# A change to a kernel

A Trainium2 kernel in raw Bass for eight cores. Each change is traced through the code before it is run; then its result is given, and at the end why.

## The kernel

This version passes the check below. Parts that the changes do not touch are left out, as marked.

~~~python
from contextlib import ExitStack
import numpy as np
import concourse.bass as bass
from concourse import mybir
F32 = mybir.dt.float32
F32R = mybir.dt.float32r
BF16 = mybir.dt.bfloat16
U8 = mybir.dt.uint8
I32 = mybir.dt.int32
ACT = mybir.ActivationFunctionType
ALU = mybir.AluOpType
AX = mybir.AxisListType
CORES = 8
P = 128
SQ, SK, D = 256, 512, 128
QT, KT = SQ // P, SK // P
H0, DK = 16, 8
SIDE = 4
# ... lines 19 to 23 left out
GH = H0 // GROUPS
# ... lines 25 to 35 left out
E0, F0 = 8, 512
FC = F0 // P
# ... lines 38 to 40 left out
JOINED = {
    "first": (("X", QT * D), ("ident", P)),
    "keys": (("ctxT", SK), ("wkT", QUADS * P), ("bk", QUADS), ("bklow", QUADS), ("klow", 1)),
    "queries": (("wqT", QUADS * P), ("bq", QUADS), ("bqlow", QUADS), ("qlow", 1)),
    "values": (("CN", KT * D), ("wvT", D), ("bv", 1), ("gx", 1), ("bx", 1)),
    "consts": (("boB", D), ("woT", D), ("sel", SIDE), ("w1c", 3 * TH), ("w2T", TH), ("w3c", P), ("b1c", 1), ("b2c", 1), ("b3c", 1)),
    "late": (("rmsw", 1), ("gwT", E0), ("rank", E0), ("b1t", E0 * FC), ("b2t", D), ("gl", D), ("bl", D), ("gout", D), ("bout", D), ("rw", E1), ("biasB", E1)),
}
LN_EPS, RMS_EPS = 1e-5, 1e-6
# ... lines 50 to 64 left out
    def wait(self, later=0):
        self.eng.wait_ge(self.sem, self.n - later)
    def done(self, ins):
        self.mark(ins)
        self.wait()
# ... lines 70 to 84 left out
def build(nc, dram, out):
    es = ExitStack()
    with es:
# ... lines 88 to 90 left out
        with nc.Block() as block:
# ... lines 92 to 113 left out
            def _(dve):
                st = Steps(dve, s["dve_steps"])
# ... lines 116 to 119 left out
def tensors(nc, es):
    t = {}
    def sb(name, shape, dt=F32):
        a = es.enter_context(nc.sbuf_tensor(name, shape, dt))
        t[name] = a
# ... lines 125 to 127 left out
        sb(name, [P, sum(n for _, n in parts)])
# ... lines 129 to 132 left out
    t["X"] = t["X"].rearrange("p (t d) -> p t d", t=QT)
    t["CN"] = t["CN"].rearrange("p (t d) -> p t d", t=KT)
# ... lines 135 to 137 left out
    t["b2t"] = t["b2t"][0:E0, :]
    t["bqs"] = t["queries"][:, QUADS * P:QUADS * P + 2 * QUADS]
    sb("Xn", [P, QT, D])
    sb("XnT", [P, SQ])
    two("XnTp", [P, SQ], F32R)
    sb("stats", [P, QT, 6])
    sb("mv", [P, QT, 2])
    sb("ystats", [P, QT, 6])
    sb("ymv", [P, QT, 2])
# ... lines 147 to 153 stand in the diff
    t["OT0"] = t["front"][:, 0:QUADS * SQ].rearrange("p (k q) -> p k q", k=QUADS)
    t["masked"] = t["front"][:, 0:NK1].rearrange("p (a k) -> p a k", a=2)
    t["OT"] = [t["front"][:, NK1 + i * SQ:NK1 + (i + 1) * SQ] for i in range(2)]
    for n in ("ksum", "qsum"):
        sb(n, [P, QUADS])
    sb("Q1", [P, QUADS, SQ], F32R)
    sb("K1", [P, QUADS, SK], F32R)
    sb("V0", [P, KT, H0, WIDE])
    sb("prodsel", [P, H0])
    sb("e1all", [P, 4 * QT * SK])
    t["e1"] = [t["e1all"][:, i * QT * SK:(i + 1) * QT * SK].rearrange("p (q k) -> p q k", q=QT) for i in range(NE1ST)]
    t["hT"] = [t["e1all"][:, i * SQ:(i + 1) * SQ] for i in range(2 * FC)]
    t["eA"] = [t["e1all"][:, i * NK1:(i + 1) * NK1].rearrange("p (a k) -> p a k", a=2) for i in range(2)]
    after = 2 * FC * SQ
# ... lines 168 to 170 left out
    sb("e2all", [P, 3 * KT * SQ])
# ... lines 172 to 186 left out
    sb("W1p0", [P, E0, F0], F32R)
    sb("W1p1", [P, E0, F0], F32R)
    t["W1p"] = [t["W1p0"], t["W1p1"]]
    sb("W2", [P, E0, FC, D])
    sb("W1raw", [P, E0, F0])
    n = KT * SQ
    room = [t["e2all"][:, i * n:(i + 1) * n] for i in range(3)]
    room += [t["W2"][:, e:e + 2, :, :].rearrange("p e c d -> p (e c d)") for e in (E0 // 2, E0 // 2 + 2)]
# ... lines 195 to 198 left out
    t["e2"] = [a.rearrange("p (j q) -> p j q", j=KT) for a in room]
    w2flat = t["W2"][:, :, :, :].rearrange("p e c d -> p (e c d)")
    t["eT"] = [a[:, 0:KJ * 2 * SQ].rearrange("p (j h q) -> p j h q", j=KJ, h=2) for a in (t["e2all"], w2flat)]
    two("gwp", [P, E0], F32R)
    for n in ("L", "ex", "base", "key", "k1", "k2", "G"):
        sb(n, [P, QT, E0])
    for n in ("mx", "den", "kmx"):
        sb(n, [P, QT])
    sb("cstats", [P, KT, 6])
    sb("cmv", [P, KT, 2])
    sb("cr1", [P, KT])
    sb("crstd", [P, KT])
# ... lines 211 to 230 left out
    t["QB"], t["Klow"] = (t["W1p"][0][:, :, :].rearrange("p e f -> p (e f)")[:, behind + i * (IC - 1) * SQ:behind + (i + 1) * (IC - 1) * SQ]
                          .rearrange("p (c q) -> p c q", c=IC - 1) for i in range(2))
    low = t["W1p"][1][:, :, :].rearrange("p e f -> p (e f)")
    t["Qlow"] = [low[:, behind + i * (IC - 1) * SQ:behind + (i + 1) * (IC - 1) * SQ].rearrange("p (c q) -> p c q", c=IC - 1) for i in range(2)]
    t["Klowc"] = t["e2all"][:, 0:(IC - 1) * SK].bitcast(F32R).rearrange("p (c k) -> p c k", c=IC - 1)
    up = [w[:, :, :].rearrange("p e f -> p (e f)") for w in t["W1p"]]
    t["upp"] = [[w[:, i * NE1 * D:(i + 1) * NE1 * D] for w in up] for i in range(2)]
    return t
def semaphores(nc, es):
# ... lines 240 to 257 stand in the diff
def load_first(sp, nc, t, s, dram):
    sp.dma_start(t["first"][:, :], dram["first"]).then_inc(s["first_loaded"], 16)
    sp.dma_start(t["values"][:, :], dram["values"]).then_inc(s["values_loaded"], 16)
    sp.dma_start(t["consts"][:, :], dram["consts"]).then_inc(s["consts_loaded"], 16)
    sp.dma_start(t["wqkvraw"], dram["wqkv"]).then_inc(s["wqkv_loaded"], 16)
def load_weights(sp, nc, t, s, dram):
    sp.dma_start(t["maskB"][:, :], dram["mask"].to_broadcast([P, SK // 4])).then_inc(s["mask_loaded"], 16)
    for h in range(2):
        e = slice(h * E0 // 2, (h + 1) * E0 // 2)
        sp.dma_start(t["W1raw"][:, e, :], dram["eW1"][:, e, :]).then_inc((s["up0a_loaded"], s["up0b_loaded"])[h], 16)
    sp.dma_start(t["late"][:, :], dram["late"]).then_inc(s["late_loaded"], 16)
    sp.dma_start(t["W2"][:, 0:E0 // 2, :, :], dram["eW2"][:, 0:E0 // 2, :, :]).then_inc(s["down0a_loaded"], 16)
# ... lines 270 to 274 left out
    sp.wait_ge(s["w1_split"], E0)
# ... lines 276 to 278 left out
    sp.dma_start(t["W2"][:, E0 // 2:E0, :, :], dram["eW2"][:, E0 // 2:E0, :, :]).then_inc(s["down0b_loaded"], 16)
# ... lines 280 to 288 left out
def move_pairs(sp, t, s):
# ... lines 290 to 295 left out
    for pairs, jobs, done in ((slice(1, 2), 2, s["pair1_moved"]), (slice(2, IC), 4, s["pairs_moved"])):
        sp.wait_ge(s["job_dve"], jobs)
# ... lines 298 to 305 left out
def store(sp, nc, t, s, out):
    sp.wait_ge(s["z_added"], NE1)
    sp.dma_start(out.rearrange("(t p) d -> p t d", p=P), t["X"][:, :, :]).then_inc(s["stored"], 16)
    sp.wait_ge(s["stored"], 16)
def root_scale(pool, st, nc, t, var, r1, out, eps, done):
    st.done(nc.gpsimd.tensor_scalar(r1, var, eps, None, ALU.add))
    nc.gpsimd.tensor_tensor(out, r1, t["mhalf"][:, 0:r1.shape[1]], ALU.pow).then_inc(done, 1)
    pool.wait_ge(done, 1)
def router_exps(pool, nc, t, shifted, done):
    pool.wait_ge(shifted, 1)
    nc.gpsimd.tensor_tensor(t["ex"][:, :, :], t["base"][:, :, :], t["ex"][:, :, :], ALU.pow).then_inc(done, 1)
    pool.wait_ge(done, 1)
def split_weights(pool, st, nc, raw, high, low):
    st.done(nc.gpsimd.tensor_copy(high, raw))
    return nc.gpsimd.tensor_tensor(low, raw, high.bitcast(F32), ALU.subtract)
# ... lines 321 to 332 stand in the diff
        pool.wait_ge(s["k_whole"], k)
        nc.gpsimd.tensor_tensor(t["K1"][:, k, :], t["Kf"], t["Kh"][:, k, :].bitcast(F32), ALU.subtract).then_inc(s["k_ready"], 1)
        pool.wait_ge(s["k_ready"], k + 1)
        pool.wait_ge(s["q_whole"], k)
        nc.gpsimd.tensor_tensor(t["Q1"][:, k, :], t["Qf"], t["Qh"][:, k, :].bitcast(F32), ALU.subtract).then_inc(s["q_ready"], 1)
        pool.wait_ge(s["q_ready"], k + 1)
    low_parts(1)
    pool.wait_ge(s["ct_out"], 1)
    split_weights(pool, st, nc, t["LT"][:, 0:SK], t["LTp"][0][:, 0:SK], t["LTp"][1][:, 0:SK]).then_inc(s["lv_ready"], 1)
# ... lines 342 to 349 left out
    pool.wait_ge(s["wqkv_split"], 2)
    low_parts(3)
    pool.wait_ge(s["features"], 1)
    split_weights(pool, st, nc, t["wkvraw"][:, k], t["wkvp"][0][:, k], t["wkvp"][1][:, k]).then_inc(s["wqkv_split"], 1)
    pool.wait_ge(s["wqkv_split"], 3)
    for e in range(E0):
        pool.wait_ge(s["up0a_loaded"] if e < E0 // 2 else s["up0b_loaded"], 16)
        if e == E0 - 1:
# ... lines 358 to 367 stand in the diff
    for i in range(2):
        last = ((i + 1) * NE1 * D - 1) // F0
# ... lines 370 to 384 stand in the diff
            dve.wait_ge(*last_ready)
        st.mark(nc.vector.bn_stats(stats[:, i, :], src[:, i, :]))
    for i in range(tiles):
        st.wait(later=tiles - 1 - i)
        ins = nc.vector.bn_aggr(mv[:, i, :], stats[:, i, :])
    ins.then_inc(done, 1)
def normed(dve, nc, t, out, src, mv, rstd, tiles, scales, done):
    dve.wait_ge(scales, 1)
    for i in range(tiles):
        ins = nc.vector.tensor_scalar(out[:, i, :], src[:, i, :], mv[:, i, 0:1], rstd[:, i:i + 1], ALU.subtract, ALU.mult)
    ins.then_inc(done, 1)
def attention0_tensor(pe, nc, t, s):
    ps = t["ps"]
    def keys(k):
# ... lines 399 to 402 left out
        nc.tensor.matmul(ps[:, K_BANK[k], :], t["wkT"][:, k * P:(k + 1) * P], t["ctxT"], start=True, stop=True).then_inc(s["k_mm"], 1)
    def queries(k):
        if k == 0:
            pe.wait_ge(s["queries_loaded"], 16)
            pe.wait_ge(s["xt_ready"], 1)
        if k >= 2:
            pe.wait_ge(s["k_whole"], k - 1)
        nc.tensor.matmul(ps[:, Q_BANK[k], 0:SQ], t["wqT"][:, k * P:(k + 1) * P], t["XnT"][:, :], start=True, stop=True).then_inc(s["q_mm"], 1)
    def values0():
        pe.wait_ge(s["values_loaded"], 16)
        pe.wait_ge(s["q_whole"], 1)
        for j in range(KT):
            mm = nc.tensor.matmul(ps[:, 5, j * P:(j + 1) * P], t["ctxT"][:, j * P:(j + 1) * P], t["wvT"], start=True, stop=True)
        mm.then_inc(s["v_mm"], 1)
    def context_transpose():
        pe.wait_ge(s["cn_ready"], 1)
        for j in range(KT):
            mm = nc.tensor.transpose(ps[:, 6, j * P:(j + 1) * P], t["CN"][:, j, :], t["ident"])
        mm.then_inc(s["ct_mm"], 1)
    def score1(h):
        base, quad = WIDE * (h % SIDE), h // SIDE
        if h % SIDE == 0:
            pe.wait_ge(s["k_ready"], quad + 1)
            pe.wait_ge(s["q_ready"], quad + 1)
# ... lines 427 to 432 left out
    def maxima_transpose(i):
        pe.wait_ge(s["s1_min"], (i + 1) * GH)
        pe.wait_ge(s["q_whole"], QUADS - 1)
# ... lines 436 to 456 left out
    def score2_free(g):
# ... lines 458 to 460 left out
        before = [x for x in range(g) if s2_banks(x)[0] == b]
        if before:
            pe.wait_ge(s["e2_ready"], before[-1] + 1)
        else:
            pe.wait_ge(s["e1_ready"], H0 if b < 4 else 1)
            pe.wait_ge(s["v_out"], 1)
# ... lines 467 to 471 left out
    def score2(g):
        score2_free(g)
        for j in range(KT):
            mm = score2_tile(g, j)
        mm.then_inc(s["s2_mm"], 1)
    def score2_pair(g):
        score2_free(g)
        score2_free(g + 1)
        for j in range(KT):
            for x in (g, g + 1):
                mm = score2_tile(x, j)
                if j == KT - 1:
                    mm.then_inc(s["s2_mm"], 1)
    def values(k, tiles=range(KT)):
        if tiles[0] == 0:
            pe.wait_ge(s["e2_ready"], SIDE * (k + 1))
            if k == 0:
                pe.wait_ge(s["v_out"], 1)
                pe.wait_ge(s["k_whole"], QUADS - 1)
# ... lines 491 to 494 left out
        for j in tiles:
            for g in range(SIDE):
                h = SIDE * k + g
                mm = nc.tensor.matmul(ps[g * WIDE:(g + 1) * WIDE, values0_bank(k), 0:SQ], t["V0"][:, j, h, :], t["e2"][h % NE2][:, j, :],
                                      start=(j == 0), stop=(j == KT - 1))
        if tiles[-1] == KT - 1:
# ... lines 501 to 519 left out
    pe.wait_ge(s["zeros_set"], 1)
# ... lines 521 to 523 left out
    pe.wait_ge(s["xn_ready"], 1)
    for i in range(QT):
        mm = nc.tensor.transpose(ps[:, 2, i * P:(i + 1) * P], t["Xn"][:, i, :], t["ident"])
    mm.then_inc(s["xt_mm"], 1)
# ... lines 528 to 562 left out
    values(0, range(1, KT))
    score2(g + 3)
    for k in range(1, QUADS - 1):
# ... lines 566 to 573 left out
        values(k, range(1, KT))
# ... lines 575 to 589 left out
    mm.then_inc(s["wo0_mm"], 1)
    keys1(2)
    keys1(3)
NV1 = 2
def context_values1(pe, nc, t, s, j):
    if j == 0:
        pe.wait_ge(s["lv_ready"], 1)
        pe.wait_ge(s["wqkv_split"], 1)
    product(nc, t["ps"][:, v1_bank(j), :], lambda p: t["LTp"][p][:, j * P:(j + 1) * P],
# ... lines 599 to 606 stand in the diff
    act.dma_start(t["queries"][:, :], dram["queries"]).then_inc(s["queries_loaded"], 16)
    def high_keys(k):
        act.wait_ge(s["k_mm"], k + 1)
        nc.scalar.activation(t["Kh"][:, k, :], ps[:, K_BANK[k], :], ACT.Identity, scale=t["klow"],
                             bias=t["bklow"][:, k:k + 1]).then_inc(s["k_high"], 1)
        if k:
            if k > 1:
                act.wait_ge(s["k_ready"], k)
            nc.scalar.activation(t["Kf"], ps[:, K_BANK[k], :], ACT.Identity, bias=t["bk"][:, k:k + 1],
                                 accum_out=t["ksum"][:, k:k + 1]).then_inc(s["k_whole"], 1)
    def high_queries(k):
        act.wait_ge(s["q_mm"], k + 1)
        nc.scalar.activation(t["Qh"][:, k, :], ps[:, Q_BANK[k], 0:SQ], ACT.Identity, scale=t["qlow"],
                             bias=t["bqlow"][:, k:k + 1]).then_inc(s["q_high"], 1)
        if k:
            if k > 1:
# ... lines 623 to 630 stand in the diff
    high_keys(0)
    act.wait_ge(s["bq_ready"], 1)
    high_queries(0)
    def exps1(h):
        act.wait_ge(s["s1_min"], h + 1)
        if h >= NE1ST:
            act.wait_ge(s["e1_used"], h - NE1ST + 1)
        for q in range(QT):
            a = nc.scalar.activation(t["e1"][h % NE1ST][:, q, :], ps[:, 2 * (h % 2) + q, :], ACT.Exp, scale=-1.0,
                                     bias=t["minv"][h // GH][:, h % SIDE, h % GH // SIDE, q:q + 1])
        a.then_inc(s["e1_ready"], 1)
    def exps2(g):
# ... lines 643 to 649 left out
        if g == NE2 - 1:
            act.wait_ge(s["w1_split"], E0)
# ... lines 652 to 654 left out
        nc.scalar.activation(t["e2"][g % NE2][:, :, :].rearrange("p j q -> p (j q)"),
                             ps[:, b:b + 2, :].rearrange("p a b -> p (a b)"), ACT.Exp,
                             scale=t["tscale"][:, c:c + 1]).then_inc(s["e2_ready"], 1)
# ... lines 658 to 660 left out
    def temperature(i):
        act.wait_ge(s["m1_mm"], i + 1)
        nc.scalar.activation(t["h1"][:, :], ps[0:TH, 7, P:P + GH], ACT.Gelu, bias=t["b1c"][:, :]).then_inc(s["g1"], 1)
        act.wait_ge(s["m2_mm"], i + 1)
        nc.scalar.activation(t["h2"][:, :], ps[0:TH, 7, P + 32:P + 32 + GH], ACT.Gelu, bias=t["b2c"][:, :]).then_inc(s["g2"], 1)
    def inverse(i):
        act.wait_ge(s["logt_ready"], i + 1)
        nc.scalar.activation(t["invt"][:, :], t["logt"][:, :], ACT.Exp, scale=-1.0).then_inc(s["invt_ready"], 1)
# ... lines 669 to 671 left out
    for h in range(H0):
        exps1(h)
# ... lines 674 to 678 left out
        if h == V_STEP:
            act.wait_ge(s["v0_set"], 1)
            act.wait_ge(s["v_mm"], 1)
            nc.scalar.copy(t["V0"][:, :, :, 0:DK], ps[:, 5, :].rearrange("p (j h d) -> p j h d", j=KT, h=H0)).then_inc(s["v_out"], 1)
        if h == CT_STEP:
            act.wait_ge(s["values_loaded"], 16)
            act.wait_ge(s["ct_mm"], 1)
            nc.scalar.activation(t["LT"][:, 0:SK], ps[:, 6, :], ACT.Identity, scale=t["gx"], bias=t["bx"]).then_inc(s["ct_out"], 1)
        if h == GH + 1:
            maxima_rows(0)
        if h == GH + 2:
            temperature(0)
        if h == LAG + 1:
            inverse(0)
        if h > LAG:
# ... lines 694 to 711 stand in the diff
    def keys0():
        dve.wait_ge(s["k_high"], 1)
        nc.vector.scalar_tensor_tensor(t["K1"][:, 0, :], ps[:, K_BANK[0], :], t["bk"][:, 0:1], t["Kh"][:, 0, :].bitcast(F32),
                                       ALU.add, ALU.subtract, t["ksum"][:, 0:1]).then_inc(s["k_ready"], 1)
    def queries0():
        dve.wait_ge(s["q_high"], 1)
        nc.vector.scalar_tensor_tensor(t["Q1"][:, 0, :], ps[:, Q_BANK[0], 0:SQ], t["bq"][:, 0:1], t["Qh"][:, 0, :].bitcast(F32),
                                       ALU.add, ALU.subtract, t["qsum"][:, 0:1]).then_inc(s["q_ready"], 1)
    nc.vector.memset(t["zeros"][:, :], 0.0).then_inc(s["zeros_set"], 1)
# ... lines 721 to 727 stand in the diff
    token_stats(dve, st, nc, t["CN"], t["cstats"], t["cmv"], KT, s["c_stats"])
    keys0()
    dve.wait_ge(s["bq_ready"], 1)
    queries0()
    dve.wait_ge(s["c_stats"], 1)
    normed(dve, nc, t, t["CN"], t["CN"], t["cmv"], t["crstd"], KT, s["c_scales"], s["cn_ready"])
    def constants():
        dve.wait_ge(s["consts_loaded"], 16)
        dve.wait_ge(s["xn_ready"], 1)
        st.mark(nc.vector.tensor_tensor(t["X"][:, :, :], t["X"][:, :, :],
                                        t["boB"].rearrange("p (a d) -> p a d", a=1).to_broadcast([P, QT, D]), ALU.add))
        for f, c in enumerate((-1.0 / (SQ * SK), -1.0 / SQ, 1.0 / (SQ * (SK - 1.0) * (SK / 2) ** 2))):
            st.mark(nc.vector.tensor_scalar(t["w1c"][:, f, :], t["w1c"][:, f, :], c, None, ALU.mult))
    def features():
        dve.wait_ge(s["k_ready"], QUADS)
        dve.wait_ge(s["q_ready"], QUADS)
        st.done(nc.vector.tensor_tensor(t["ksum"][:, :], t["ksum"][:, :], t["qsum"][:, :], ALU.mult))
        for i in range(GROUPS):
            ins = nc.vector.tensor_tensor(
                t["prodsel"][:, i * GH:(i + 1) * GH].rearrange("p (g k) -> p g k", g=SIDE),
                t["sel"].rearrange("p (g a) -> p g a", a=1).to_broadcast([P, SIDE, GQ]),
                t["ksum"][:, i * GQ:(i + 1) * GQ].rearrange("p (a k) -> p a k", a=1).to_broadcast([P, SIDE, GQ]), ALU.mult)
        ins.then_inc(s["features"], 1)
    def row_min(h):
        dve.wait_ge(s["s1_mm"], h + 1)
        nc.vector.tensor_reduce(t["minv"][h // GH][:, h % SIDE, h % GH // SIDE, :], ps[:, 2 * (h % 2):2 * (h % 2) + QT, :], AX.X,
                                ALU.min).then_inc(s["s1_min"], 1)
    def variances(i):
# ... lines 756 to 758 left out
        st.mark(nc.vector.tensor_tensor(m, b[:, :, 1], b[:, :, 4], ALU.add))
        st.mark(nc.vector.tensor_tensor(d, b[:, :, 1], b[:, :, 4], ALU.subtract))
        st.mark(nc.vector.tensor_tensor(m2, b[:, :, 2], b[:, :, 5], ALU.add))
        st.wait()
        st.mark(nc.vector.tensor_tensor(dd, d, d, ALU.mult))
        st.mark(nc.vector.reciprocal(r, m))
        st.wait()
        st.mark(nc.vector.scalar_tensor_tensor(v, dd, SK / 4.0, m2, ALU.mult, ALU.add))
        st.mark(nc.vector.tensor_tensor(r2, r, r, ALU.mult))
        st.wait()
        nc.vector.tensor_tensor(t["fvar"][i][:, :], v, r2, ALU.mult).then_inc(s["f_ready"], 1)
    def temperature_log(i):
        dve.wait_ge(s["m3_mm"], i + 1)
        st.done(nc.vector.tensor_scalar(t["logt"][:, :], ps[:, 7, P + 64:P + 64 + GH], t["b3c"][:, :], LOG_T_MIN, ALU.add, ALU.max))
        nc.vector.tensor_scalar(t["logt"][:, :], t["logt"][:, :], LOG_T_MAX, None, ALU.min).then_inc(s["logt_ready"], 1)
    def temperature_scale(i):
        dve.wait_ge(s["invt_ready"], i + 1)
        nc.vector.tensor_scalar(t["tscale"][:, i * GH:(i + 1) * GH], t["invt"][:, :], -0.5 / C0, None,
                                ALU.mult).then_inc(s["t_ready"], 1)
# ... lines 778 to 811 left out
    st.done(nc.vector.reciprocal(t["rz"][:, :, :], o[:, :, :, DK]))
    for q in range(QT):
        ins = nc.vector.tensor_tensor(t["On"][:, q, :].rearrange("p (h d) -> p h d", h=H0), o[:, q, :, 0:DK],
                                      t["rz"][:, q, :].rearrange("p (h a) -> p h a", a=1).to_broadcast([P, H0, DK]), ALU.mult)
    ins.then_inc(s["on_ready"], 1)
    dve.wait_ge(s["wo0_mm"], 1)
    nc.vector.tensor_tensor(t["X"][:, :, :], t["X"][:, :, :], ps[:, 2:2 + QT, 0:P],
                            ALU.add).then_inc(s["x1_ready"], 1)
def experts0_tensor(pe, nc, t, s):
    ps = t["ps"]
    keep_busy(nc, t, 5, 6)
    pe.wait_ge(s["xn1_ready"], 1)
    for i in range(QT):
        mm = nc.tensor.transpose(ps[:, 7, i * P:(i + 1) * P], t["Xn"][:, i, :], t["ident"][:, :])
    mm.then_inc(s["xt1_mm"], 1)
    keep_busy(nc, t, 2, 6)
    pe.wait_ge(s["xt1_high"], 1)
    pe.wait_ge(s["k1_low"], 2)
    def low():
        pe.wait_ge(s["xt1_low"], 1)
    def up(e):
        pe.wait_ge(s["w1_split"], e + 1)
        if e >= 2:
            pe.wait_ge(s["h_out"], (e - 1) * FC)
        for f in range(FC):
            mm = product(nc, ps[:, 2 * (e % 2) + f // 2, (f % 2) * SQ:(f % 2 + 1) * SQ], lambda p: t["W1p"][p][:, e, f * P:(f + 1) * P],
                         lambda p: t["XnTp"][p][:, :], low if e == 0 and f == 0 else None)
            if f % 2:
                mm.then_inc(s["h_mm"], 1)
    def down(e):
        pe.wait_ge(s["down0a_loaded"] if e < E0 // 2 else s["down0b_loaded"], 16)
        pe.wait_ge(s["h_out"], (e + 1) * FC)
# ... lines 844 to 847 left out
        for i in range(QT):
            for f in range(FC):
                mm = nc.tensor.matmul(ps[:, 4 + e % 2, i * P:(i + 1) * P], t["hT"][(e % 2) * FC + f][:, i * P:(i + 1) * P],
                                      t["W2"][:, e, f, :], start=(f == 0), stop=(f == FC - 1))
        mm.then_inc(s["y_mm"], 1)
    up(0)
    pe.wait_ge(s["gw_split"], 1)
    for i in range(QT):
        mm = product(nc, ps[:, 6, i * E0:(i + 1) * E0], lambda p: t["XnTp"][p][:, i * P:(i + 1) * P], lambda p: t["gwp"][p][:, :])
    mm.then_inc(s["l0_mm"], 1)
    for e in range(E0):
        if e + 1 < E0:
            up(e + 1)
        if e == 2:
            pe.wait_ge(s["gates0"], 1)
            for i in range(QT):
                mm = nc.tensor.transpose(ps[0:E0, 7, i * P:(i + 1) * P], t["G"][:, i, :], t["ident"][:, :])
            mm.then_inc(s["gt_mm"], 1)
        if e == 3:
            pe.wait_ge(s["gt_out"], 1)
            for i in range(QT):
                mm = nc.tensor.matmul(ps[:, 6, i * P:(i + 1) * P], t["GT"][:, i * P:(i + 1) * P], t["b2t"][:, :], start=True, stop=True)
            mm.then_inc(s["bias_mm"], 1)
# ... lines 871 to 877 stand in the diff
    for e in range(E0):
        for f in range(FC):
            act.wait_ge(s["h_mm"], (e * FC + f) // 2 + 1)
            if f == 0 and e >= 2:
                act.wait_ge(s["y_mm"], e - 1)
            nc.scalar.activation(t["hT"][(e % 2) * FC + f], ps[:, 2 * (e % 2) + f // 2, (f % 2) * SQ:(f % 2 + 1) * SQ],
                                 ACT.Silu, bias=t["b1t"][:, e * FC + f:e * FC + f + 1]).then_inc(s["h_out"], 1)
        if e == 2:
            act.wait_ge(s["gt_mm"], 1)
            nc.scalar.copy(t["GT"][:, :], ps[0:E0, 7, 0:SQ]).then_inc(s["gt_out"], 1)
def over_experts(a):
    return a[:, :].rearrange("p (t a) -> p t a", a=1).to_broadcast([P, QT, E0])
def over_tiles(a):
    return a[:, :].rearrange("p (a e) -> p a e", a=1).to_broadcast([P, QT, E0])
def first_of_max(st, nc, t, dst, src):
    st.done(nc.vector.tensor_reduce(t["mx"][:, :], src[:, :, :], AX.X, ALU.max))
    st.done(nc.vector.tensor_tensor(t["key"][:, :, :], src[:, :, :], over_experts(t["mx"]), ALU.is_equal))
    st.done(nc.vector.tensor_tensor(t["key"][:, :, :], t["key"][:, :, :], over_tiles(t["rank"]), ALU.mult))
    st.done(nc.vector.tensor_reduce(t["kmx"][:, :], t["key"][:, :, :], AX.X, ALU.max))
    st.done(nc.vector.tensor_tensor(dst[:, :, :], t["key"][:, :, :], over_experts(t["kmx"]), ALU.is_equal))
def router_weights(dve, st, nc, w, wp, done):
    st.done(nc.vector.tensor_copy(wp[0][:, :], w[:, :]))
    nc.vector.tensor_tensor(wp[1][:, :], w[:, :], wp[0][:, :].bitcast(F32), ALU.subtract).then_inc(done, 1)
def experts0_vector(dve, st, nc, t, s):
    ps = t["ps"]
    dve.wait_ge(s["x1_ready"], 1)
    token_stats(dve, st, nc, t["X"], t["stats"], t["mv"], QT, s["x1_stats"])
    def low_keys1(m):
        dve.wait_ge(s["k1_high"], m + 1)
# ... lines 907 to 915 stand in the diff
    nc.vector.scalar_tensor_tensor(t["XnTp"][1][:, :], ps[:, 7, 0:SQ], t["rmsw"][:, :], t["XnTp"][0][:, :].bitcast(F32), ALU.mult,
                                   ALU.subtract).then_inc(s["xt1_low"], 1)
    low_keys1(3)
    router_weights(dve, st, nc, t["gwT"], t["gwp"], s["gw_split"])
    router_weights(dve, st, nc, t["rw"], t["rwp"], s["rw_split"])
    dve.wait_ge(s["l0_mm"], 1)
    st.done(nc.vector.tensor_copy(t["L"][:, :, :].rearrange("p t e -> p (t e)"), ps[:, 6, 0:QT * E0]))
    first_of_max(st, nc, t, t["k1"], t["L"])
    nc.vector.tensor_tensor(t["ex"][:, :, :], t["L"][:, :, :], over_experts(t["mx"]), ALU.subtract).then_inc(s["shifted0"], 1)
    dve.wait_ge(s["exps0"], 1)
    st.done(nc.vector.tensor_reduce(t["den"][:, :], t["ex"][:, :, :], AX.X, ALU.add))
    st.done(nc.vector.reciprocal(t["den"][:, :], t["den"][:, :]))
    nc.vector.tensor_tensor(t["G"][:, :, :], t["k1"][:, :, :], over_experts(t["den"]), ALU.mult).then_inc(s["gates0"], 1)
    dve.wait_ge(s["gates0"], 1)
    for e in range(E0):
        dve.wait_ge(s["y_mm"], e + 1)
        for i in range(QT):
# ... lines 933 to 936 left out
            ins = nc.vector.scalar_tensor_tensor(t["X"][:, i, :], ps[:, 4 + e % 2, i * P:(i + 1) * P], t["G"][:, i, e:e + 1],
                                                 t["X"][:, i, :], ALU.mult, ALU.add)
# ... lines 939 to 941 left out
        if e == 3:
            dve.wait_ge(s["bias_mm"], 1)
            st.wait()
            dve.wait_ge(s["y_added"], e + 1)
            st.done(nc.vector.tensor_tensor(t["X"][:, :, :], t["X"][:, :, :], ps[:, 6, 0:SQ].rearrange("p (t d) -> p t d", t=QT), ALU.add))
        if e == 3:
# ... lines 948 to 950 left out
            nc.vector.tensor_scalar(masked[:, 0:SK], t["maskB"][:, :].bitcast(U8), 0.0, MASKED, ALU.is_equal, ALU.mult).then_inc(s["masked_ready"], 1)
# ... lines 952 to 969 left out
def attention1_tensor(pe, nc, t, s):
    ps = t["ps"]
    pe.wait_ge(s["h_out"], E0 * FC)
    for j in range(NV1, KT):
        context_values1(pe, nc, t, s, j)
    keep_busy(nc, t, 8, 0)
    pe.wait_ge(s["xn2_ready"], 1)
    for i in range(QT):
        mm = nc.tensor.transpose(ps[:, 7, i * P:(i + 1) * P], t["Xn"][:, i, :], t["ident"][:, :])
    mm.then_inc(s["lat_mm"], 1)
    keep_busy(nc, t, 2, 0)
    pe.wait_ge(s["wqkv_split"], 3)
    pe.wait_ge(s["lat_high"], 1)
    def low():
        pe.wait_ge(s["lat_low"], 1)
    def job(n):
        kind, m, bank = JOBS[n]
        if kind == "V":
            pe.wait_ge(s["job_act"], n)
            pe.wait_ge(s["job_dve"], n)
# ... lines 990 to 999 left out
        mm.then_inc(s["job_mm"], 1)
    def low_keys():
        pe.wait_ge(s["job_dve"], 2)
    def score(u):
        h, q = u // QT, u % QT
        r = slice(64 * (h % 2), 64 * (h % 2) + DH)
        if u == 0:
            pe.wait_ge(s["job_act"], 2)
            pe.wait_ge(s["job_dve"], 1)
        if u == 1:
            pe.wait_ge(s["v1_out"], KT)
        if u >= 2:
            pe.wait_ge(s["s_min"], u - 1)
# ... lines 1013 to 1028 left out
        mm.then_inc(s["s_mm"], 1)
    def transposes(u):
        pe.wait_ge(s["e_ready"], u + 1)
        if u:
            pe.wait_ge(s["et_dve"], u)
            pe.wait_ge(s["et_act"], u)
        else:
            pe.wait_ge(s["qlow_ready"], 1)
        for j in range(KJ):
            mm = nc.tensor.transpose(ps[:, 4 + j // 3, (j % 3) * P:(j % 3 + 1) * P], t["eA"][u % 2][:, j // 3, (j % 3) * P:(j % 3 + 1) * P],
                                     t["ident"][:, :])
            if j % 3 == 2:
                mm.then_inc(s["et_mm"], 1)
    def values(c, part):
        if part == 0:
            pe.wait_ge(s["et_dve"], 4 * (c + 1))
            pe.wait_ge(s["et_act"], 4 * (c + 1))
            if c == 0:
                pe.wait_ge(s["job_act"], len(JOBS))
                pe.wait_ge(s["job_dve"], len(JOBS))
            if c == IC - 1:
                pe.wait_ge(s["s_min"], UNITS)
            elif c:
                pe.wait_ge(s["y_added1"], c)
# ... lines 1053 to 1057 left out
        if part == 2:
            mm.then_inc(s["pv1_mm"], 1)
    def project(c):
        if c == 0:
            pe.wait_ge(s["wod_loaded"], 16)
        pe.wait_ge(s["ot_out"], c + 1)
        for r in range(2):
# ... lines 1065 to 1067 left out
            mm.then_inc(s["wo1_mm"], 1)
# ... lines 1069 to 1079 left out
        if u == VALUES_UNIT:
            job(EARLY + 1)
        if u >= 4 and u % 4 and u < UNITS - 1:
            values(u // 4 - 1, u % 4 - 1)
        if u >= 8 and u % 4 == 0:
            project(u // 4 - 2)
    project(IC - 2)
    for part in range(3):
        values(IC - 1, part)
# ... lines 1089 to 1098 stand in the diff
        kind, m, bank = JOBS[n]
        act.wait_ge(s["job_mm"], n + 1)
        if kind == "V":
            ins = nc.scalar.copy(t["V1"][:, KT, :, :], ps[:, bank, :].rearrange("p (h d) -> p h d", h=H1))
        else:
            src, high, _ = job_view(t, n)
            ins = nc.scalar.activation(high, src, ACT.Copy, scale=-1.0 / DH if kind == "Q" else 1.0)
        ins.then_inc(s["job_act"], 1)
    def exps(u):
        act.wait_ge(s["s_min"], u + 1)
        e = t["eA"][u % 2]
        nc.scalar.activation(e, e, ACT.Exp, scale=-1.0, bias=t["mn"][:, u % 2:u % 2 + 1],
                             accum_out=t["den1"][:, u:u + 1]).then_inc(s["e_ready"], 1)
    def output_copy(c):
        act.wait_ge(s["pv1_mm"], c + 1)
        if c >= 2:
            act.wait_ge(s["wo1_mm"], 2 * (c - 1))
        nc.scalar.copy(t["OT"][c % 2], ps[:, values1_bank(c), 0:SQ]).then_inc(s["ot_out"], 1)
# ... lines 1117 to 1122 left out
    for u in range(UNITS):
        c, r, q = u // 4, u // QT % 2, u % QT
        if u >= 8 and u % 4 == 0:
            output_copy(c - 2)
        if u == UNITS - 1:
            output_copy(IC - 2)
        act.wait_ge(s["et_mm"], 2 * u + 2)
        if c >= 2:
            act.wait_ge(s["pv1_mm"], c - 1)
        nc.scalar.copy(t["eT"][c % 2][:, 3:6, r, q * P:(q + 1) * P], ps[:, 5, 0:3 * P].rearrange("p (j q) -> p j q", q=P)).then_inc(s["et_act"], 1)
        if u + 2 < UNITS:
# ... lines 1134 to 1140 stand in the diff
    token_stats(dve, st, nc, t["X"], t["stats"], t["mv"], QT, s["x2_stats"], last_ready=(s["y_added"], E0))
    dve.wait_ge(s["x2_stats"], 1)
# ... lines 1143 to 1149 stand in the diff
    dve.wait_ge(s["lat_high"], 1)
    nc.vector.tensor_tensor(t["LTp"][1][:, SK:NK1], ps[:, 7, 0:SQ], t["LTp"][0][:, SK:NK1].bitcast(F32), ALU.subtract).then_inc(s["lat_low"], 1)
    def job(n):
        kind, m, bank = JOBS[n]
        if kind == "V":
            dve.wait_ge(s["job_mm"], n + 1)
            ins = nc.vector.tensor_copy(t["V1"][:, KT + 1, :, :], ps[:, bank + 1, :].rearrange("p (h d) -> p h d", h=H1))
        else:
            dve.wait_ge(s["job_act"], n + 1)
            src, high, low = job_view(t, n)
            if kind == "Q" and m == 0:
                ins = nc.vector.scalar_tensor_tensor(low[:, 0, :], src[:, 0, :], -1.0 / DH, high[:, 0, :].bitcast(F32), ALU.mult, ALU.subtract)
# ... lines 1162 to 1168 left out
        ins.then_inc(s["job_dve"], 1)
    def low_queries(src, high, pairs, places):
        for r in range(2):
            half = own_half(r)
            ins = nc.vector.scalar_tensor_tensor(t["Qlow"][r][half, places, :], src[half, pairs, :], -1.0 / DH,
                                                 high[half, pairs, :].bitcast(F32), ALU.mult, ALU.subtract)
# ... lines 1175 to 1178 left out
    def row_min(u):
        dve.wait_ge(s["s_mm"], u + 1)
        if u >= 2:
            dve.wait_ge(s["et_mm"], 2 * (u - 1))
        nc.vector.tensor_tensor_reduce(t["eA"][u % 2], ps[:, 2 * (u % 2):2 * (u % 2) + 2, 0:HALFK], t["masked"], 1.0, 3e38, ALU.add,
                                       ALU.min, t["mn"][:, u % 2:u % 2 + 1]).then_inc(s["s_min"], 1)
    def inverse_sums(c):
        dve.wait_ge(s["e_ready"], 4 * (c + 1))
        st.done(nc.vector.reciprocal(t["rz1"][:, 4 * c:4 * c + 4], t["den1"][:, 4 * c:4 * c + 4]))
    def add_heads(c):
        for r in range(2):
            dve.wait_ge(s["wo1_mm"], 2 * c + r + 1)
            for q in range(QT):
                u = 4 * c + r * QT + q
                part, scale = ps[:, project_bank(c) + r, (QT + q) * P:(QT + q + 1) * P], t["rz1"][:, u:u + 1]
                if u < QT:
                    ins = nc.vector.tensor_scalar(t["y"][:, q, :], part, scale, None, ALU.mult)
                else:
                    if r == 0 and q:
                        dve.wait_ge(s["y_added1"], c)
                    else:
                        st.wait(later=r)
                    ins = nc.vector.scalar_tensor_tensor(t["y"][:, q, :], part, scale, t["y"][:, q, :], ALU.mult, ALU.add)
                if r and q:
                    ins.then_inc(s["y_added1"], 1)
# ... lines 1204 to 1214 left out
    for u in range(UNITS):
        c, r, q = u // 4, u // QT % 2, u % QT
        dve.wait_ge(s["et_mm"], 2 * u + 1)
        if c >= 2:
            dve.wait_ge(s["pv1_mm"], c - 1)
        nc.vector.tensor_copy(t["eT"][c % 2][:, 0:3, r, q * P:(q + 1) * P], ps[:, 4, 0:3 * P].rearrange("p (j q) -> p j q", q=P)).then_inc(s["et_dve"], 1)
# ... lines 1221 to 1227 left out
        if u == UNITS - 2:
            st.done(nc.vector.tensor_tensor(t["X"][:, :, :], t["X"][:, :, :],
                                            t["bout"][:, :].rearrange("p (a d) -> p a d", a=1).to_broadcast([P, QT, D]), ALU.add))
            inverse_sums(IC - 2)
    inverse_sums(IC - 1)
    for c in range(IC - 2, IC):
        add_heads(c)
    st.wait()
    token_stats(dve, st, nc, t["y"], t["ystats"], t["ymv"], QT, s["y_stats"], last_ready=(s["y_added1"], IC))
    dve.wait_ge(s["y_stats"], 1)
# ... lines 1238 to 1244 stand in the diff
            st.mark(ins)
    ins.then_inc(s["x3_ready"], 1)
PLACE = [E1, *range(E1)]
NHID = 3
DOWN1_BANKS = (3, 4, 5, 7)
def down1_bank(e):
    return DOWN1_BANKS[e % len(DOWN1_BANKS)]
def up1(t, i, p, e):
    return t["upp"][i][p][:, PLACE[e] * D:(PLACE[e] + 1) * D]
def experts1_tensor(pe, nc, t, s):
    ps = t["ps"]
    keep_busy(nc, t, 26, 3)
    pe.wait_ge(s["xn3_ready"], 1)
    for i in range(QT):
        mm = nc.tensor.transpose(ps[:, 7, i * P:(i + 1) * P], t["Xn"][:, i, :], t["ident"][:, :])
    mm.then_inc(s["xt3_mm"], 1)
# ... lines 1261 to 1263 left out
    pe.wait_ge(s["rw_split"], 1)
    pe.wait_ge(s["xt3_high"], 1)
    def router():
        pe.wait_ge(s["xt3_low"], 1)
        for i in range(QT):
            mm = product(nc, ps[:, 6, i * E1:(i + 1) * E1], lambda p: t["XnTp"][p][:, i * P:(i + 1) * P], lambda p: t["rwp"][p][:, :])
        mm.then_inc(s["l1_mm"], 1)
# ... lines 1271 to 1281 left out
        for i in range(QT):
            mm = nc.tensor.matmul(ps[:, down1_bank(e), i * P:(i + 1) * P], t["hid"][e % NHID][:, i * P:(i + 1) * P], t["wd"][:, PLACE[e], :],
                                  start=True, stop=True)
        mm.then_inc(s["z_mm"], 1)
    up(0)
    up(1)
    for e in range(NE1):
        if e + 2 < NE1:
            up(e + 2)
# ... lines 1291 to 1301 stand in the diff
            act.wait_ge(s["hid_ready"], e - NHID + 1)
        nc.scalar.activation(t["hid"][NHID + e % NHID], ps[:, e % NHID, 0:SQ], ACT.Silu).then_inc(s["silu"], 1)
def experts1_vector(dve, st, nc, t, s):
    ps = t["ps"]
# ... lines 1306 to 1312 stand in the diff
        dve.wait_ge(s["silu"], e + 1)
        if e >= NHID:
            dve.wait_ge(s["z_mm"], e - NHID + 1)
        nc.vector.tensor_tensor(t["hid"][e % NHID], t["hid"][NHID + e % NHID], ps[:, e % NHID, SQ:2 * SQ], ALU.mult).then_inc(s["hid_ready"], 1)
    def add(e):
        dve.wait_ge(s["z_mm"], e + 1)
        if e == 0:
            ins = nc.vector.tensor_tensor(t["X"][:, :, :], t["X"][:, :, :], ps[:, down1_bank(0), 0:SQ].rearrange("p (t d) -> p t d", t=QT), ALU.add)
        else:
            for i in range(QT):
# ... lines 1323 to 1326 left out
                ins = nc.vector.scalar_tensor_tensor(t["X"][:, i, :], ps[:, down1_bank(e), i * P:(i + 1) * P], t["G"][:, i, e - 1:e],
                                                     t["X"][:, i, :], ALU.mult, ALU.add)
# ... lines 1329 to 1331 left out
    dve.wait_ge(s["l1_mm"], 1)
    logits = ps[:, 6, 0:QT * E1].rearrange("p (t e) -> p t e", t=QT)
    st.done(nc.vector.tensor_reduce(t["mx"][:, :], logits, AX.X, ALU.max))
    nc.vector.tensor_tensor(t["ex"][:, :, :], logits, over_experts(t["mx"]), ALU.subtract).then_inc(s["shifted1"], 1)
    dve.wait_ge(s["exps1"], 1)
    st.done(nc.vector.tensor_reduce(t["den"][:, :], t["ex"][:, :, :], AX.X, ALU.add))
    st.done(nc.vector.reciprocal(t["den"][:, :], t["den"][:, :]))
    st.done(nc.vector.tensor_tensor(t["ex"][:, :, :], t["ex"][:, :, :], over_experts(t["den"]), ALU.mult))
    st.done(nc.vector.tensor_tensor(t["L"][:, :, :], t["ex"][:, :, :], over_tiles(t["biasB"]), ALU.add))
    first_of_max(st, nc, t, t["k1"], t["L"])
    hidden(0)
    st.done(nc.vector.scalar_tensor_tensor(t["L"][:, :, :], t["k1"][:, :, :], -3e38, t["L"][:, :, :], ALU.mult, ALU.add))
    first_of_max(st, nc, t, t["k2"], t["L"])
    hidden(1)
    st.done(nc.vector.tensor_tensor(t["k1"][:, :, :], t["k1"][:, :, :], t["k2"][:, :, :], ALU.add))
    st.done(nc.vector.tensor_tensor(t["G"][:, :, :], t["k1"][:, :, :], t["ex"][:, :, :], ALU.mult))
    for e in range(NE1):
        if e + 2 < NE1:
            hidden(e + 2)
        add(e)
def kernel(**inputs):
# ... lines 1353 to 1380 left out
    pieces = {
# ... lines 1382 to 1389 left out
        "rmsw": col("L0_ffn_rms_w"), "gwT": v["L0_ffn_gate_w"].T, "rank": rows(np.arange(E0, 0, -1, dtype=np.float32)),
        "b1t": v["L0_ffn_b1"].reshape(E0 * FC, P).T, "b2t": v["L0_ffn_b2"],
# ... lines 1392 to 1403 left out
    shared = {
# ... lines 1405 to 1407 left out
        "eW2": w(v["L0_ffn_W2"].reshape(E0, FC, P, D).transpose(2, 0, 1, 3)),
# ... lines 1409 to 1412 left out
    for b in range(CORES):
        own = {"X": tiles(v["x"][b]), "CN": tiles(v["ctx_1024"][b]), "ctxT": v["ctx_1024"][b].T}
# ... lines 1415 to 1425 left out
~~~

## The check

Each version is built for the chip and then run in the instruction-level simulator with its race detector on. The run must end, and the outputs must be finite and agree with the reference within bounds. A version can fail by a data race, a semaphore race, a deadlock, NaN or inf, wrong values, a read of memory that it has not written, or a refusal by the build. The simulator fills memory that was never written with NaN and refuses most reads of bytes that still belong to an earlier tile.

## Change 1, to the kernel above

~~~diff
--- before.py
+++ after.py
@@ -147,7 +147,8 @@
     for n in ("rstd", "r1", "yr1", "yrstd"):
         sb(n, [P, QT])
     sb("mhalf", [P, KT])
-    sb("unused", [P, 1])
+    sb("unused", [P, 16])
+    sb("eps", [P, 2])
     sb("zeros", [P, 512], BF16)
     sb("front", [P, NK1 + 2 * SQ])
     t["GT"] = t["front"][0:E0, NK1 + SQ:NK1 + 2 * SQ]
@@ -240,18 +241,18 @@
     names = """
     first_loaded keys_loaded queries_loaded values_loaded consts_loaded late_loaded wqkv_loaded mask_loaded
     up0a_loaded up0b_loaded down0a_loaded down0b_loaded up1_loaded wod_loaded
-    dve_steps pool_steps v0_set zeros_set
-    x_stats x_scales xn_ready xt_mm xt_ready k_mm k_high k_ready q_mm q_high q_ready v_mm v_out bq_ready k_whole q_whole
+    dve_steps pool_steps v0_set zeros_set eps_set
+    x_stats x_root x_scale xn_ready xt_mm xt_ready k_mm k_high k_ready q_mm q_high q_ready v_mm v_out bq_ready k_whole q_whole
     c_stats c_scales cn_ready ct_mm ct_out lv_ready
     s1_mm s1_min e1_ready e1_used max_mm max_out max_rows0 max_rows1 f_ready features m1_mm g1 m2_mm g2 m3_mm
     logt_ready invt_ready t_ready s2_mm e2_ready pv_mm ot0_out ot0_mm on_ready on_mm on_out wo0_mm x1_ready
     v1_mm v1_out k1_mm k1_high k1_low masked_ready wqkv_split
-    x1_stats x1_scales xn1_ready xt1_mm xt1_high xt1_low gw_split l0_mm shifted0 exps0 gates0 gt_mm gt_out bias_mm
+    x1_stats x1_root x1_scale xn1_ready xt1_mm xt1_high xt1_low gw_split l0_mm shifted0 exps0 gates0 gt_mm gt_out bias_mm
     w1_split h_mm h_out y_mm y_added x2_ready
     kc_moved pair1_moved pairs_moved qlow_zeroed qlow_ready
-    x2_stats x2_scales xn2_ready lat_mm lat_high lat_low job_mm job_act job_dve
-    s_mm s_min e_ready et_mm et_dve et_act pv1_mm ot_out wo1_mm y_added1 y_stats y_scales x3_ready
-    x3_stats x3_scales xn3_ready xt3_mm xt3_high xt3_low rw_split l1_mm shifted1 exps1
+    x2_stats x2_root x2_scale xn2_ready lat_mm lat_high lat_low job_mm job_act job_dve
+    s_mm s_min e_ready et_mm et_dve et_act pv1_mm ot_out wo1_mm y_added1 y_stats y_root y_scale x3_ready
+    x3_stats x3_root x3_scale xn3_ready xt3_mm xt3_high xt3_low rw_split l1_mm shifted1 exps1
     up1_split u_mm silu hid_ready z_mm z_added stored
     """.split()
     return {n: es.enter_context(nc.semaphore(n)) for n in names}
@@ -321,12 +322,13 @@
 def gpsimd_program(pool, nc, t, s, dram):
     st = Steps(pool, s["pool_steps"])
     st.done(nc.gpsimd.memset(t["mhalf"][:, :], -0.5))
+    st.done(nc.gpsimd.memset(t["eps"][:, 0:1], LN_EPS))
+    nc.gpsimd.memset(t["eps"][:, 1:2], RMS_EPS * LN_EPS).then_inc(s["eps_set"], 1)
+    pool.wait_ge(s["eps_set"], 1)
     st.done(nc.gpsimd.memset(t["base"][:, :, :], E))
     st.done(nc.gpsimd.memset(t["V0"][:, :, :, DK:WIDE], 0.0))
     nc.gpsimd.memset(t["V0"][:, :, :, DK:DK + 1], 1.0).then_inc(s["v0_set"], 1)
     pool.wait_ge(s["v0_set"], 1)
-    pool.wait_ge(s["x_stats"], 1)
-    root_scale(pool, st, nc, t, t["mv"][:, :, 1], t["r1"][:, :], t["rstd"][:, :], LN_EPS, s["x_scales"])
     pool.wait_ge(s["c_stats"], 1)
     root_scale(pool, st, nc, t, t["cmv"][:, :, 1], t["cr1"][:, :], t["crstd"][:, :], LN_EPS, s["c_scales"])
     def low_parts(k):
@@ -358,10 +360,6 @@
             pool.wait_ge(s["f_ready"], GROUPS)
         split_weights(pool, st, nc, t["W1raw"][:, e, :], t["W1p"][0][:, e, :], t["W1p"][1][:, e, :]).then_inc(s["w1_split"], 1)
         pool.wait_ge(s["w1_split"], e + 1)
-    pool.wait_ge(s["x1_stats"], 1)
-    st.done(nc.gpsimd.tensor_scalar(t["r1"][:, :], t["mv"][:, :, 1], 1.0 + RMS_EPS, RMS_EPS * LN_EPS, ALU.mult, ALU.add))
-    nc.gpsimd.tensor_tensor(t["rstd"][:, :], t["r1"][:, :], t["mhalf"][:, 0:QT], ALU.pow).then_inc(s["x1_scales"], 1)
-    pool.wait_ge(s["x1_scales"], 1)
     router_exps(pool, nc, t, s["shifted0"], s["exps0"])
     pool.wait_ge(s["gates0"], 1)
     pool.wait_ge(s["up1_loaded"], 16)
@@ -370,15 +368,9 @@
         pool.wait_ge(s["h_mm"], (last + 1) * FC // 2)
         split_weights(pool, st, nc, t["up_raw"][i], t["upp"][i][0], t["upp"][i][1]).then_inc(s["up1_split"], 1)
         pool.wait_ge(s["up1_split"], i + 1)
-    pool.wait_ge(s["x2_stats"], 1)
-    root_scale(pool, st, nc, t, t["mv"][:, :, 1], t["r1"][:, :], t["rstd"][:, :], LN_EPS, s["x2_scales"])
     for i in range(2):
         nc.gpsimd.memset(t["Qlow"][i][other_half(i), :, :].bitcast(F32), 0.0).then_inc(s["qlow_zeroed"], 1)
     pool.wait_ge(s["qlow_zeroed"], 2)
-    pool.wait_ge(s["y_stats"], 1)
-    root_scale(pool, st, nc, t, t["ymv"][:, :, 1], t["yr1"][:, :], t["yrstd"][:, :], LN_EPS, s["y_scales"])
-    pool.wait_ge(s["x3_stats"], 1)
-    root_scale(pool, st, nc, t, t["mv"][:, :, 1], t["r1"][:, :], t["rstd"][:, :], LN_EPS, s["x3_scales"])
 def token_stats(dve, st, nc, src, stats, mv, tiles, done, last_ready=None):
     for i in range(tiles):
         if last_ready and i == tiles - 1:
@@ -599,8 +591,14 @@
             lambda p: t["wkvp"][p][:, INNER:2 * INNER]).then_inc(s["v1_mm"], 1)
 def v1_bank(j):
     return 7 if j < NV1 else j
-def load_table(nc, t, function):
-    nc.scalar.activation(t["unused"][:, :], t["mhalf"][:, 0:1], function)
+def load_table(nc, t, function, n):
+    nc.scalar.activation(t["unused"][:, n:n + 1], t["eps"][:, 0:1], function)
+def root(act, nc, t, out, var, stats, done, scale=1.0, eps=0):
+    act.wait_ge(stats, 1)
+    nc.scalar.activation(out[:, :], var, ACT.Sqrt, scale=scale, bias=t["eps"][:, eps:eps + 1]).then_inc(done, 1)
+def inverse_root(dve, nc, out, r, rooted, done):
+    dve.wait_ge(rooted, 1)
+    nc.vector.reciprocal(out[:, :], r[:, :]).then_inc(done, 1)
 def attention0_scalar(act, nc, t, s, dram):
     ps = t["ps"]
     act.dma_start(t["keys"][:, :], dram["keys"]).then_inc(s["keys_loaded"], 16)
@@ -623,8 +621,10 @@
                 act.wait_ge(s["q_ready"], k)
             nc.scalar.activation(t["Qf"], ps[:, Q_BANK[k], 0:SQ], ACT.Identity, bias=t["bq"][:, k:k + 1],
                                  accum_out=t["qsum"][:, k:k + 1]).then_inc(s["q_whole"], 1)
-    act.wait_ge(s["pool_steps"], 1)
-    load_table(nc, t, ACT.Exp)
+    act.wait_ge(s["eps_set"], 1)
+    load_table(nc, t, ACT.Sqrt, 0)
+    root(act, nc, t, t["r1"], t["mv"][:, :, 1], s["x_stats"], s["x_root"])
+    load_table(nc, t, ACT.Exp, 1)
     act.wait_ge(s["xt_mm"], 1)
     nc.scalar.activation(t["XnT"][:, :], ps[:, 2, 0:SQ], ACT.Copy, scale=-C0).then_inc(s["xt_ready"], 1)
     act.wait_ge(s["keys_loaded"], 16)
@@ -694,18 +694,21 @@
             exps2(h - LAG - 1)
         if h == H0 - 1:
             maxima_rows(1)
-    load_table(nc, t, ACT.Gelu)
+    load_table(nc, t, ACT.Gelu, 2)
     temperature(1)
-    load_table(nc, t, ACT.Exp)
+    load_table(nc, t, ACT.Exp, 3)
     for g in range(H0 - LAG - 1, H0):
         exps2(g)
         if g == H0 - LAG:
             inverse(1)
+    load_table(nc, t, ACT.Sqrt, 4)
     high_keys1(0)
     high_keys1(1)
     act.wait_ge(s["on_mm"], 1)
     nc.scalar.copy(t["OnT"][:, :], ps[:, 7, 0:SQ]).then_inc(s["on_out"], 1)
     high_keys1(2)
+    root(act, nc, t, t["r1"], t["mv"][:, :, 1], s["x1_stats"], s["x1_root"], 1.0 + RMS_EPS, 1)
+    load_table(nc, t, ACT.Silu, 5)
     high_keys1(3)
 def attention0_vector(dve, st, nc, t, s):
     ps = t["ps"]
@@ -721,7 +724,8 @@
     dve.wait_ge(s["first_loaded"], 16)
     token_stats(dve, st, nc, t["X"], t["stats"], t["mv"], QT, s["x_stats"])
     dve.wait_ge(s["x_stats"], 1)
-    normed(dve, nc, t, t["Xn"], t["X"], t["mv"], t["rstd"], QT, s["x_scales"], s["xn_ready"])
+    inverse_root(dve, nc, t["rstd"], t["r1"], s["x_root"], s["x_scale"])
+    normed(dve, nc, t, t["Xn"], t["X"], t["mv"], t["rstd"], QT, s["x_scale"], s["xn_ready"])
     dve.wait_ge(s["queries_loaded"], 16)
     nc.vector.tensor_scalar(t["bqs"], t["bqs"], -C0, None, ALU.mult).then_inc(s["bq_ready"], 1)
     dve.wait_ge(s["values_loaded"], 16)
@@ -871,7 +875,6 @@
         down(e)
 def experts0_scalar(act, nc, t, s):
     ps = t["ps"]
-    load_table(nc, t, ACT.Silu)
     act.wait_ge(s["late_loaded"], 16)
     act.wait_ge(s["xt1_mm"], 1)
     nc.scalar.activation(t["XnTp"][0][:, :], ps[:, 7, 0:SQ], ACT.Identity, scale=t["rmsw"][:, :]).then_inc(s["xt1_high"], 1)
@@ -907,9 +910,10 @@
         low = t["Klowc"][:, m - 1, :] if m else t["Kc"][1][:, 0, 0:SK]
         nc.vector.tensor_tensor(low, ps[:, K1_BANK[m], :], t["Kc"][0][:, m, 0:SK].bitcast(F32), ALU.subtract).then_inc(s["k1_low"], 1)
     low_keys1(0)
+    dve.wait_ge(s["x1_stats"], 1)
+    inverse_root(dve, nc, t["rstd"], t["r1"], s["x1_root"], s["x1_scale"])
+    normed(dve, nc, t, t["Xn"], t["X"], t["mv"], t["rstd"], QT, s["x1_scale"], s["xn1_ready"])
     low_keys1(1)
-    dve.wait_ge(s["x1_stats"], 1)
-    normed(dve, nc, t, t["Xn"], t["X"], t["mv"], t["rstd"], QT, s["x1_scales"], s["xn1_ready"])
     low_keys1(2)
     dve.wait_ge(s["late_loaded"], 16)
     dve.wait_ge(s["xt1_high"], 1)
@@ -1089,10 +1093,13 @@
     project(IC - 1)
 def attention1_scalar(act, nc, t, s):
     ps = t["ps"]
-    load_table(nc, t, ACT.Exp)
+    load_table(nc, t, ACT.Sqrt, 6)
     for j in range(NV1, KT):
         act.wait_ge(s["v1_mm"], j + 1)
         nc.scalar.copy(t["V1"][:, j, :, :], ps[:, v1_bank(j), :].rearrange("p (h d) -> p h d", h=H1)).then_inc(s["v1_out"], 1)
+        if j == KT - 2:
+            root(act, nc, t, t["r1"], t["mv"][:, :, 1], s["x2_stats"], s["x2_root"])
+    load_table(nc, t, ACT.Exp, 7)
     act.wait_ge(s["lat_mm"], 1)
     nc.scalar.copy(t["LTp"][0][:, SK:NK1], ps[:, 7, 0:SQ]).then_inc(s["lat_high"], 1)
     def job(n):
@@ -1134,7 +1141,9 @@
             exps(u + 2)
         if u == VALUES_UNIT:
             job(EARLY + 1)
+    load_table(nc, t, ACT.Sqrt, 8)
     output_copy(IC - 1)
+    root(act, nc, t, t["yr1"], t["ymv"][:, :, 1], s["y_stats"], s["y_root"])
 def attention1_vector(dve, st, nc, t, s):
     ps = t["ps"]
     st.wait()
@@ -1143,7 +1152,8 @@
     for i in range(QT):
         st.mark(nc.vector.scalar_tensor_tensor(t["Xn"][:, i, :], t["X"][:, i, :], t["mv"][:, i, 0:1], t["gl"], ALU.subtract, ALU.mult))
     st.wait()
-    dve.wait_ge(s["x2_scales"], 1)
+    inverse_root(dve, nc, t["rstd"], t["r1"], s["x2_root"], s["x2_scale"])
+    dve.wait_ge(s["x2_scale"], 1)
     for i in range(QT):
         ins = nc.vector.scalar_tensor_tensor(t["Xn"][:, i, :], t["Xn"][:, i, :], t["rstd"][:, i:i + 1], t["bl"], ALU.mult, ALU.add)
     ins.then_inc(s["xn2_ready"], 1)
@@ -1238,7 +1248,8 @@
     for q in range(QT):
         st.mark(nc.vector.scalar_tensor_tensor(t["y"][:, q, :], t["y"][:, q, :], t["ymv"][:, q, 0:1], t["gout"], ALU.subtract, ALU.mult))
     st.wait()
-    dve.wait_ge(s["y_scales"], 1)
+    inverse_root(dve, nc, t["yrstd"], t["yr1"], s["y_root"], s["y_scale"])
+    dve.wait_ge(s["y_scale"], 1)
     for q in range(QT):
         ins = nc.vector.scalar_tensor_tensor(t["X"][:, q, :], t["y"][:, q, :], t["yrstd"][:, q:q + 1], t["X"][:, q, :], ALU.mult, ALU.add)
         if q < QT - 1:
@@ -1291,11 +1302,13 @@
         down(e)
 def experts1_scalar(act, nc, t, s):
     ps = t["ps"]
+    root(act, nc, t, t["r1"], t["mv"][:, :, 1], s["x3_stats"], s["x3_root"])
+    load_table(nc, t, ACT.Exp, 9)
     act.wait_ge(s["xt3_mm"], 1)
     nc.scalar.copy(t["XnTp"][0][:, :], ps[:, 7, 0:SQ]).then_inc(s["xt3_high"], 1)
     act.wait_ge(s["shifted1"], 1)
     nc.scalar.activation(t["ex"][:, :, :], t["ex"][:, :, :], ACT.Exp).then_inc(s["exps1"], 1)
-    load_table(nc, t, ACT.Silu)
+    load_table(nc, t, ACT.Silu, 10)
     for e in range(NE1):
         act.wait_ge(s["u_mm"], e + 1)
         if e >= NHID:
@@ -1306,7 +1319,8 @@
     st.wait()
     token_stats(dve, st, nc, t["X"], t["stats"], t["mv"], QT, s["x3_stats"], last_ready=(s["x3_ready"], 1))
     dve.wait_ge(s["x3_stats"], 1)
-    normed(dve, nc, t, t["Xn"], t["X"], t["mv"], t["rstd"], QT, s["x3_scales"], s["xn3_ready"])
+    inverse_root(dve, nc, t["rstd"], t["r1"], s["x3_root"], s["x3_scale"])
+    normed(dve, nc, t, t["Xn"], t["X"], t["mv"], t["rstd"], QT, s["x3_scale"], s["xn3_ready"])
     dve.wait_ge(s["xt3_high"], 1)
     nc.vector.tensor_tensor(t["XnTp"][1][:, :], ps[:, 7, 0:SQ], t["XnTp"][0][:, :].bitcast(F32), ALU.subtract).then_inc(s["xt3_low"], 1)
     def hidden(e):
~~~

### Trace

1. Hunks in order.
- tensors: `unused` grows to [P, 16], `eps` [P, 2] is new.
- semaphores: `eps_set`, five `*_root` and five `*_scale` names, replacing five `*_scales`.
- Pool start: two `eps` memsets; the x root goes. Pool middle: the x1 root goes. Pool end: the x2 wait and root before the `Qlow` memsets go, as do the y and x3 roots after them.
- Helpers: `load_table` takes a column; `root` (ACT Sqrt) and `inverse_root` (DVE reciprocal) are new.
- attention0 scalar: `eps_set` wait, roots for x and x1, table loads 0 to 5.
- DVE: x and x1 use `inverse_root`; `low_keys1(1)` moves behind the x1 `normed`.
- attention1: x2 root at j == KT-2, table loads 6 to 8, y root. experts1: x3 root, loads 9 and 10.

2. New names. Is `eps` written before its readers? Pool runs `st.done(memset(eps[:, 0:1], LN_EPS))`, then the second memset increments `eps_set`. The first was already waited on, so `act.wait_ge(s["eps_set"], 1)` covers both columns. Columns 0 to 10 of `unused` fit in 16, each written once. SBUF grows by 15*4 + 2*4 = 68 bytes per partition before padding. Semaphores grow by six.

3. Numbers. x, x2, y, x3: sqrt(var + 1e-5), then reciprocal, equals the former power of -0.5. x1: scale is 1 + RMS_EPS and bias is column 1, RMS_EPS*LN_EPS = 1e-11, the same expression the Pool evaluated. Bias is a [P, 1] fp32 SBUF operand and output is fp32 SBUF, both legal on ACT. VectorE's reciprocal plus a Sqrt ACTIVATE is the route that the Trainium skill's ScalarE page recommends for Rsqrt.

4. Is the x chain ordered? DVE `x_stats` -> ACT `root` -> `x_root` -> DVE reciprocal -> `x_scale` -> `normed`, which waits on `scales`. ACT reads both tiles' variances, while only the last `bn_aggr` increments; the queue is strict FIFO by the PSUM page, and the increment belongs to the later of the two. `r1` is rewritten for x1 only after `x1_stats`, which DVE issues after waiting on `x_scale`. The old `r1` read has therefore completed.

5. Is `rstd` rewritten under a reader? x1's normed increments `xn1_ready`; PE waits on it and increments `xt1_mm`; ACT then increments `xt1_high`, on which DVE waits before reaching x2. x2 reaches DVE again through `xn2_ready`, `lat_mm`, `lat_high`. Both are closed by semaphores.

6. Does x1 deadlock? ACT runs `high_keys1(2)` before root, so it needs PE's `keys1(2)`. DVE has done only `low_keys1(0)` by then. If `keys1(2)` waited for `k1_low` >= 2, a cycle would exist; its body is left out. PE's later explicit `pe.wait_ge(s["k1_low"], 2)`, after the x1 transposes, would be redundant in that case, so the printed code does not show such a cycle. After normed, DVE runs `low_keys1(1)`, and that wait is met. No printed line closes a cycle.

7. Does x2 deadlock? ACT's loop has j = 2 and 3. At j = 2 it needs `v1_mm` >= 3, which PE gives after `h_out` = 32; `down(7)` precedes that on PE. DVE reaches `x2_stats` through `y_added` = 8. ACT then roots and copies j = 3, while PE waits for `xn2_ready` without needing `v1_out`. It proceeds. y: ACT does `output_copy(IC - 1)`, PE projects, DVE adds and gives `y_stats`, then root. x3 follows the same form.

8. Removed Pool waits. x_stats and x1_stats were followed by `c_stats` and by `shifted0`, each later on DVE than the stats concerned. The x2 removal needs its own look, because what follows is
`nc.gpsimd.memset(t["Qlow"][i][other_half(i), :, :].bitcast(F32), 0.0)`.
Formerly `pool.wait_ge(s["x2_stats"], 1)` preceded it. What did that wait protect?

9. Where `Qlow` lives: `low = t["W1p"][1]` flattened, at `behind + i * (IC - 1) * SQ`. W1p[1] holds the low parts of the layer 0 expert weights, 8*512 = 4096 columns, expert e at 512e to 512e+511. `ex` is [P, QT, 8] and is combined whole with logits of E1 columns, so E1 = 8. PLACE then has 9 entries, taken as NE1 = 9. A V job's bank of 512 columns over H1 heads and the four `keys1` chunks give IC = 4, so each Qlow is 3*256 = 768 columns and both are 1536.
The value of `behind` is left out. `upp` occupies 0 to 2*9*128 = 2304 and is still needed in experts1, so `behind` >= 2304; fitting in 4096 gives `behind` <= 2560. For either end, columns 2560 to 3839 are inside the Qlow pair: all of expert 5 and 6 and part of 7.

10. What does Pool wait for before the memsets now?
- `gates0` >= 1, `up1_loaded` >= 16.
- i = 0: last = (1152-1)//512 = 2, `h_mm` >= 3*4//2 = 6.
- i = 1: last = (2304-1)//512 = 4, `h_mm` >= 5*4//2 = 10.
- `up1_split` >= 1 and 2, Pool's own.
Each `up(e)` gives 2 increments of `h_mm`, so 10 means up(0) to up(4) are complete. Nothing covers up(5), up(6) and up(7), whose `product` reads `t["W1p"][p][:, e, ...]` for p = 1 over all partitions.

11. Could something else order them? `x2_stats` came after `y_added` = E0, hence after `down(7)` and `up(7)`. That edge is gone from Pool. `gates0` comes from DVE before its expert loop. The `up1_loaded` DMA's issue point is left out; were it behind every `up`, the `h_mm` waits would be pointless, and up1 is meant to be split while experts run. So at `h_mm` = 10, after the second split, Pool may store zeros in columns of experts 5 to 7 while PE still has to read them. For the half partitions that are zeroed, write and read are unordered.

12. Consequence. If the zeros land early, the low parts are lost, a small numerical error in an fp32r product. The detector sees the unordered Pool write and PE reads whatever the timing. Later consumers of `qlow_zeroed` still come after the memset, so no hang arises.

13. Weighing. Roots, tables and `rstd`/`r1` reuse are ordered by named semaphores. The remaining risk in step 6 rests on unseen lines. The `Qlow` memset against up(5) to up(7) rests on printed waits, and its missing order holds on every schedule. The forecast is a data race on `W1p1` between Pool and PE.

Verdict before the run: it fails with a data race (chance of passing: 6 in 100).

### Result

The version failed with a data race.

~~~text
RaceCondition: Single-core race (core 0)
WRITE(W1p1) without proper synchronization with prior op READ(W1p1) which is PE instruction #368, but this WRITE is only synchronized with PE instructions through #356.
Prior Instruction I-707 :  PE Matmult out=[dt.float32@ps_set+1024:[[4096, 128], [1, 256]]] in=[dt.float32r@XnTp0_set:[[256, 128], [1, 256]], dt.float32r@W1p1_set+2560:[[4096, 128], [1, 128]]] start_tensor_calc=False stop_tensor_calc=False tile_size=(128, 128) tile_position=(0, 0) 
Current Instruction I-209 :  PL Memset wait:S[up1_split]>=2 out=[dt.float32@W1p1_set+264448:[[4096, 64], [1, 768]]] mode=Const constant=0  update:S[qlow_zeroed]++1
~~~

## Trying a fix

Steps 9 to 11 found this. PE #368 reads W1p1 column 2560, expert 5; the Pool memset I-209 starts at 264448 = 64*4096 + 2304, so it zeroes columns 2304 to 3071 while ordered only through PE #356. The deleted wait on `x2_stats` must return before both memsets.

~~~diff
--- before.py
+++ after.py
@@ -369,4 +369,5 @@
         split_weights(pool, st, nc, t["up_raw"][i], t["upp"][i][0], t["upp"][i][1]).then_inc(s["up1_split"], 1)
         pool.wait_ge(s["up1_split"], i + 1)
+    pool.wait_ge(s["x2_stats"], 1)
     for i in range(2):
         nc.gpsimd.memset(t["Qlow"][i][other_half(i), :, :].bitcast(F32), 0.0).then_inc(s["qlow_zeroed"], 1)
~~~

`x2_stats` follows `y_added` = 8, hence `down(7)` and every `up`, so both memsets come after all PE reads of W1p1. The root itself stays off Pool. No cycle arises, because DVE reaches `x2_stats` with only Pool work that precedes the new wait. No space or semaphore is added. What remains is a fault hidden behind the first one, most plausibly where `low_keys1(1)` moved, since the bodies of `keys1` and `high_keys1` are left out. Chance of passing: 88 in 100.

The patched version passed the check.

It was not run on a chip. The patch cures the fault but adds more order than the printed reads of the layer 0 weights need: `x2_stats` also waits for `down(7)`, the last adds and the statistics, so the memsets give up overlap with them. The root stays off Pool. The forecast's "all PE reads of W1p1" is too wide: PE later reads `Qlow` and the low half of `upp` there.

## Why change 1 failed

The deciding rule is on the Trainium skill's overview page: engines are ordered by semaphores alone, and unsynchronised access to the same memory is a real hazard. Before the change, the wait that led into the x2 root also protected the `Qlow` memsets behind it. On a chip Pool could otherwise zero low weights before PE reads them and lose those correction terms; how often, or how large the error, was not measured.

The trace in hindsight. The cause was reached. Steps 8 to 11 decided it and hold. The message fixes what step 9 could only bound: `behind` is 2304, with 768 columns in each `Qlow`.

Step 11 guessed where the `up1_loaded` DMA is issued; the message settles that it orders nothing past PE #356. Step 6 rested on the unseen body of `keys1`; the patched version keeps that order and passes, so no deadlock lies there in the simulator. The trace named no second fault, and the run shows none.

To carry over. When a change moves work off an engine and deletes its waits, check what each deleted wait also ordered for the next instructions on that engine, above all writes into a buffer that aliases one still being read, and count which iterations the remaining waits cover.
